# A change to a kernel

A Trainium2 kernel in raw Bass. Each change is traced through the code before it is run; then its result is given, and at the end why.

## The inputs

The reference program's inputs, by name, type and shape:

~~~text
x: float32 [8, 100, 256]
ctx_1024: float32 [8, 361, 256]
mask_Bx1x1xS2_bf1: bool [8, 1, 1, 361]
g_xattn: float32 [2]
g_ffn: float32 [2]
L0_xattn_Wq: float32 [256, 1024]
L0_xattn_Wkv: float32 [256, 2048]
L0_xattn_Wout: float32 [1024, 256]
L0_xattn_bout: float32 [256]
L0_ffn_w_ln1: float32 [256]
L0_ffn_Wq: float32 [256, 1024]
L0_ffn_Wkva: float32 [256, 64]
L0_ffn_Wkvb: float32 [32, 512]
L0_ffn_Wo: float32 [1024, 256]
L0_ffn_w_ln2: float32 [256]
L0_ffn_Wgate: float32 [256, 8]
L0_ffn_expert_bias: float32 [8]
L0_ffn_Wg: float32 [8, 256, 128]
L0_ffn_Wu: float32 [8, 256, 128]
L0_ffn_Wd: float32 [8, 128, 256]
L0_ffn_sWg: float32 [1, 256, 128]
L0_ffn_sWu: float32 [1, 256, 128]
L0_ffn_sWd: float32 [1, 128, 256]
L1_xattn_w_q: float32 [256, 256]
L1_xattn_b_q: float32 [256]
L1_xattn_w_k: float32 [256, 256]
L1_xattn_b_k: float32 [256]
L1_xattn_w_v: float32 [256, 256]
L1_xattn_b_v: float32 [256]
L1_xattn_w_o: float32 [256, 256]
L1_xattn_b_o: float32 [256]
L1_ffn_centroid: float32 [8, 256]
L1_ffn_Wg: float32 [8, 256, 684]
L1_ffn_bg: float32 [8, 684]
L1_ffn_W1: float32 [8, 256, 684]
L1_ffn_b1: float32 [8, 684]
L1_ffn_W2: float32 [8, 684, 256]
L1_ffn_b2: float32 [8, 256]
~~~

## The kernel

This version passes the check below. Parts that the changes do not touch are left out, as marked.

~~~python
from contextlib import ExitStack
import numpy as np
import concourse.bass as bass
from concourse import mybir
F32 = mybir.dt.float32
BF16 = mybir.dt.bfloat16
F32R = mybir.dt.float32r
U8 = mybir.dt.uint8
ALU = mybir.AluOpType
ACT = mybir.ActivationFunctionType
AX_X = mybir.AxisListType.X
B, S, D = 8, 100, 256
KV = 361
KVE = KV + KV % 2
T = B * S
P = 128
KD = D // P
HALF = T // 2
HB = HALF // S
H0, DH0 = 16, 64
TI0 = H0 * DH0 // P
NC = -(-KV // S)
NOPE = ROPE = LAT = 32
# ... lines 24 to 30 left out
CH = 121
CHS = [CH, CH, KV - 2 * CH]
NEG = -1.0e30
EPS = 1e-5
THETA = 100000.0
def program(nc, t):
    with ExitStack() as ctx:
        base = {}
        def sb(name, shape, dt=F32):
            base[name] = -(-nc.sbuf_base // 32) * 32
            return ctx.enter_context(nc.sbuf_tensor(name, shape, dt))
        def part(name, shape, region, at):
            return nc.alloc_sbuf_tensor_at(name, shape, F32R, offset=base[region] + 4 * at)
        TURN, MIX = 4, 8
        NPC = TURN + 3
        X = sb("X", [P, KD, T])
        Y = sb("Y", [P, KD, T])
        XC = sb("XC", [P, KD, T])
        SQ = sb("SQ", [P, KD, T])
        STD = sb("STD", [P, 2, HALF])
        CTX = sb("CTX", [P, 3, KD, KVE])
        RQ = sb("RQ", [P, 6400])
        RO = sb("RO", [P, 6400])
        RW = sb("RW", [P, 12640])
        RB = sb("RB", [P, 11400])
        WK = sb("WK", [P, 6, 400])
        IDN = sb("IDN", [P, P])
        AVG = sb("AVG", [P, P])
        HS = sb("HS", [P, TI0 * H0])
        CS = sb("CS", [P, 2, S])
        CM = sb("CM", [S, S])
        PAR = sb("PAR", [P, 8])
        RANK = sb("RANK", [S, 8])
        ONES = sb("ONES", [P, S])
        COLS = sb("COLS", [P, 16])
        G4 = sb("G4", [P, 4])
        TG = sb("TG", [P, 4])
        GB = sb("GB", [P, 4])
        SM0 = sb("SM0", [H0, 6, S])
        RT = sb("RT", [S, 14, B * 8])
        RTC = sb("RTC", [S, 8, B])
        EB = sb("EB", [S, 8])
        UNIT = sb("UNIT", [40, 8], F32R)
        B2E = sb("B2E", [40, D])
        SM1 = sb("SM1", [S, 3, 6])
        PS = ctx.enter_context(nc.psum_tensor("PS", [P, 8, 512], F32))
        def cut(region, at, n, parts=P):
            return region[0:parts, at:at + n]
        WQ0 = cut(RW, 0, 2048).rearrange("p (k c) -> p k c", k=KD)
        WKV0 = cut(RW, 2048, 4096).rearrange("p (k c) -> p k c", k=KD)
        WOUT0 = cut(RW, 6144, 2048).rearrange("p (t c) -> p t c", t=TI0)
        PROD = cut(RW, 8192, 1200).rearrange("p (s c) -> p s c", s=3)
        VSB = cut(RW, 9392, 1200).rearrange("p (s c) -> p s c", s=3)
        PV = cut(RW, 10592, 800).rearrange("p (s c) -> p s c", s=2)
        SE = cut(RW, 11392, 1200, H0).rearrange("p (s c) -> p s c", s=3)
        SPREAD = part("SPREAD", [H0, TI0, P], "SQ", 0)
        WKV0H = part("WKV0H", [P, KD, 2 * TI0 * P], "RB", 6912)
        WKV0L = part("WKV0L", [P, KD, 2 * TI0 * P], "RW", 2048)
        CTXH = part("CTXH", [P, 3, KD, KVE], "WK", 0)
        CTXL = part("CTXL", [P, 3, KD, KVE], "CTX", 0)
        OTH = part("OTH", [P, TI0, T], "RQ", 0)
        OTL = part("OTL", [P, TI0, T], "RO", 0)
        WOUT0H = part("WOUT0H", [P, TI0, D], "RW", 0)
        WOUT0L = part("WOUT0L", [P, TI0, D], "RW", 6144)
        PRODH = part("PRODH", [P, 4, HALF], "XC", 0)
        PRODL = part("PRODL", [P, 4, HALF], "Y", 0)
        HSR = part("HSR", [P, TI0 * H0], "RB", 3328 + 4 * HALF)
        SEH = part("SEH", [H0, 2, HALF], "RB", 3328)
        SEL = part("SEL", [H0, 2, HALF], "RB", 3328 + 2 * HALF)
        QT0 = cut(RQ, 0, TI0 * T).rearrange("p (t c) -> p t c", t=TI0)
        OT0 = cut(RO, 0, TI0 * T).rearrange("p (t c) -> p t c", t=TI0)
        WQT = cut(RB, 0, 2048).rearrange("p (t c) -> p t c", t=8)
        GKV = cut(RB, 2048, 1024).rearrange("p (t c) -> p t c", t=8)
        WKVA = cut(RB, 3072, 256).rearrange("p (k c) -> p k c", k=KD)
        WQA = cut(RB, 3328, 2048).rearrange("p (k c) -> p k c", k=KD)
        BDV = cut(RB, 5376, 512).rearrange("p (t c) -> p t c", t=4)
        WO0 = cut(RB, 5888, 1024).rearrange("p (t c) -> p t c", t=4)
        WOA = cut(RB, 6912, 1024).rearrange("p (t c) -> p t c", t=4)
        CK = cut(RB, 7936, 800)
        CK2 = cut(RB, 8736, 800)
        CKM = cut(RB, 0, 1600).rearrange("p (a c) -> p a c", a=2)
        CMB = cut(RB, 1600, S // 2, S).bitcast(BF16)
        IDNB = cut(RB, 1600 + S // 2, S // 2, S).bitcast(BF16)
        PT0 = cut(RB, 9536, 1600, S).rearrange("p (s c) -> p s c", s=2)
        LT = cut(RB, 11136, 256, S).rearrange("p (b c) -> p b c", b=B)
        QP = QT0
        UT = cut(RO, 0, 3200).rearrange("p (t c) -> p t c", t=4)
        SMB = cut(RO, 3200, 800, S).rearrange("p (s c) -> p s c", s=2)
        PB = cut(RO, 4000, 2400, S).rearrange("p (s c) -> p s c", s=3)
# ... lines 120 to 125 left out
        XH = part("XH", [P, KD, T], "RO", 0)
        XL = part("XL", [P, KD, T], "RO", KD * T)
        HTH = part("HTH", [P, 3, HALF], "RO", 2 * KD * T)
        HTL = part("HTL", [P, 3, HALF], "RO", 2 * KD * T + 3 * HALF)
        WTS = part("WTS", [40, T], "SQ", 0)
# ... lines 131 to 133 left out
        MKB = cut(RW, 9698, 2888, S).rearrange("p (b c) -> p b c", b=B)
        QCH = part("QCH", [P, KD, T], "RQ", 0)
        QCL = part("QCL", [P, KD, T], "RQ", KD * T)
        VP = cut(RQ, 3200, 3072, CH).rearrange("p (s a c d) -> p s a c d", s=2, a=2, c=3)
        KTH = [part("KTH0", [P, KD, KVE], "WK", 4 * HALF), part("KTH1", [P, KD, KVE], "XC", 0)]
        KTL = part("KTL", [P, 2, KD, KVE], "RW", 4480)
        QXH = part("QXH", [P, 2, KD, 8, S], "RO", 0)
        QXL = part("QXL", [P, 2, KD, 8, S], "RO", 3200)
        SMK = SQ[:, :, :].rearrange("p k c -> p (k c)")[0:S, 0:4 * KV].rearrange("p (s c) -> p s c", s=4)
        OT1 = Y
        PC = cut(RB, 8544, NPC * 3 * CH, S).rearrange("p (s c) -> p s c", s=NPC)
        PTC = WK[0:CH, 0:4, 0:3 * S]
        WEB = cut(RQ, 0, E1 * T).rearrange("p (e c) -> p e c", e=E1)
        CHUNK = 4 * CW1 + CT1 * D
        RING = RB[:, 0:2 * CHUNK].rearrange("p (s c) -> p s c", s=2)
        BIAS1 = cut(RW, 0, 2 * NCH1 * CT1)
        WEX = [cut(RW, 192 + 2 * CHUNK + j * T, T) for j in range(5)] + [Y[:, j, :] for j in range(2)]
        UNITX_IN = cut(RB, 8544, (E1 - 1) * P, 40)
        UNITX = part("UNITX", [40, (E1 - 1) * P], "RB", 8544 + (E1 - 1) * P)
        CENT = cut(RW, 96, 16).rearrange("p (k c) -> p k c", k=KD)
        CENT2 = cut(RW, 112, 16).rearrange("p (k c) -> p k c", k=KD)
        CSQ = cut(RW, 144, 8, S)
        CENTSQ = cut(RW, 128, 16).rearrange("p (k c) -> p k c", k=KD)
        RINGH = part("RINGH", [P, 2, CHUNK], "RW", 192)
        RINGL = part("RINGL", [P, 2, CHUNK], "RB", 0)
        B2H = part("B2H", [40, D], "RO", 5600)
        B2L = part("B2L", [40, D], "RO", 5600 + D)
        RTH = part("RTH", [S, B * 8], "RT", 11 * B * 8)
        RTX = RT[:, 6:11, :].rearrange("p a c -> p (a c)").rearrange("p (b c) -> p b c", c=40)
        SIL = WK[:, 0:3, :]
        HT = WK[:, 3:6, :]
        QS = WK[:, 0:3, :]
        SH = WK[:, 3:6, :]
# ... lines 167 to 196 left out
        sem = {n: ctx.enter_context(nc.semaphore(n)) for n in names}
        def half(n):
            return slice(n * HALF, (n + 1) * HALF)
        def tok(b):
            return slice(b * S, (b + 1) * S)
        NORM = [(X, XC, "layer"), (X, Y, "layer"), (Y, XC, 0), (Y, XC, 2), (X, XC, "layer"), (X, XC, "layer")]
        LAYER = {0: 0, 1: 1, 4: 2, 5: 3}
        SOURCE = [("", lambda n: 0), ("a_added_to_x", lambda n: 2 * n + 2), ("norm_done", lambda n: 2 + n + 1),
# ... lines 205 to 209 left out
        def ring(e):
            return expert(RING[:, e % 2, :])
        def expert(r):
            return (r[:, 0:2 * CW1].rearrange("p (k c) -> p k c", k=KD),
                    r[:, 2 * CW1:4 * CW1].rearrange("p (k c) -> p k c", k=KD),
                    r[:, 4 * CW1:CHUNK].rearrange("p (m c) -> p m c", m=CT1))
        def weights_of(which, tile):
            if which == 0:
                return WEB[:, tile, :]
            e = tile * P // HID1
            last = min((tile + 1) * P, E1 * HID1) - 1
            return WEB[:, e, :] if last // HID1 == e else WEX[e]
        def spreads(which):
            both = []
            for e in range(E1):
                both.append((UNIT[:, e:e + 1].to_broadcast([40, P]), WEB[:, e, :]))
                if which and e + 1 < E1:
                    both.append((UNITX[:, e * P:(e + 1) * P], WEX[e]))
            return both
        SPREADS = [E1, 2 * E1 - 1]
        def tile_of0(part_, e, down):
            gu, d = {"raw": (WGU0, WD0), "high": (WGU0H, WD0H), "low": (WGU0L, WD0L)}[part_]
            return d[:, e, :] if down else gu[:, :, e * I0:(e + 1) * I0]
        def tile_of(r, m, down):
            if down:
                return expert(r)[2][:, m, :]
            return r[:, 0:4 * CW1].rearrange("p (w c) -> p w c", w=4)[:, :, m * P:(m + 1) * P]
        W_PIECES = [9, 11, 13, 15]
        LAG0 = 3
        def key_bank(b, m):
            return 6 if b == 0 and m == 1 else 7
        def w_piece(w, i):
            return w[:, :, i * (TI0 // 2) * P:(i + 1) * (TI0 // 2) * P]
        SPLIT = CT1
        HEADS1 = [(ti, par, j) for ti in range(KD) for par in range(2) for j in range(4)]
        PARTS = [0, 1, 5, 6, 9, 10, 13]
        PIECES = [2, 7, 11, 14]
# ... lines 247 to 249 left out
            def load(dst, src, name):
                sp.dma_start(dst, src).then_inc(sem[name], 16)
# ... lines 252 to 262 left out
            def load_ctx(i):
                b = i % B
                if i >= 3:
                    j = i - 3
                    if j < B:
                        sp.wait_ge(sem["a_values_summed"], TI0 * (j + 1))
                    else:
                        sp.wait_ge(sem["c_values_summed"], 2 * (j - B + 1))
                load(CTX[:, i % 3, :, 0:KV], t["ctxT"][:, b, :, :], f"context_loaded{i % 3}")
# ... lines 272 to 288 left out
            def load_expert(e):
                g, u, d = ring(e)
                if e >= 2:
                    if N0 + 2 * CT1 * (e - 1) > 0:
                        sp.wait_ge(sem["down_summed"], N0 + 2 * CT1 * (e - 1))
                load(g, t["WG1"][e], f"chunk_loaded{e % 2}")
                load(u, t["WU1"][e], f"chunk_loaded{e % 2}")
                load(d, t["WD1"][e], f"chunk_loaded{e % 2}")
# ... lines 297 to 314 left out
        def _(pe):
            def mm(out, lhsT, rhs, start, stop):
                return pe.matmul(out, lhsT, rhs, start=start, stop=stop)
# ... lines 318 to 343 left out
                m.then_inc(sem["a_query_summed"], 1)
# ... lines 345 to 347 left out
            def sim(b, ti):
                i = TI0 * b + ti
                pe.wait_ge(sem["a_products_low_ready"], i + 1)
                if b > 1:
                    pe.wait_ge(sem["a_shifted"], b - 1)
                pe.wait_ge(sem["pads_set"], 4)
                out, heads = PS[0:H0, 2 + b % 2, 0:KVE], HSR[:, ti * H0:(ti + 1) * H0]
                mm(out, heads, PRODH[:, i % 4, 0:KVE], ti == 0, False)
                mm(out, heads, PRODL[:, i % 4, 0:KVE], False, ti == TI0 - 1).then_inc(sem["a_similarity_summed"], 1)
            def project_a(out, b, tile):
                cols = slice(tile * P, (tile + 1) * P)
                for k in range(KD):
                    mm(out, WKV0H[:, k, cols], CTXH[:, b % 3, k, :], k == 0, False)
                    mm(out, WKV0H[:, k, cols], CTXL[:, b % 3, k, :], False, False)
                    m = mm(out, WKV0L[:, k, cols], CTXH[:, b % 3, k, :], False, k == 1)
                return m
            def keys(b):
                pe.wait_ge(sem["a_context_low_ready"], b + 1)
                for ti in range(TI0):
                    i = TI0 * b + ti
                    if i > 1:
                        pe.wait_ge(sem["a_products_ready"], i - 1)
                    if 1 + ti // 4 > 0:
                        pe.wait_ge(sem["a_weights_low_ready"], 1 + ti // 4)
                    pe.wait_ge(sem["pads_set"], 3)
                    project_a(PS[:, i % 2, 0:KVE], b, ti).then_inc(sem["a_keys_summed"], 1)
                    if ti >= LAG0:
                        sim(b, ti - LAG0)
            def values(b):
                pe.wait_ge(sem["a_spread_rows_built"], 1)
                pe.wait_ge(sem["a_weights_low_ready"], 4)
                for ti in range(TI0):
                    i = TI0 * b + ti
                    if i > 1:
                        pe.wait_ge(sem["a_values_copied"], i - 1)
                    project_a(PS[:, 4 + i % 2, 0:KVE], b, TI0 + ti).then_inc(sem["a_values_summed"], 1)
                    if ti < LAG0 and b + 1 < B:
                        sim(b + 1, TI0 - LAG0 + ti)
                    pe.wait_ge(sem["a_probs_low_ready"], b + 1)
                    if i > 1:
                        pe.wait_ge(sem["a_weighted"], i - 1)
                    mm(PS[:, 6 + i % 2, 0:KVE], SPREAD[:, ti, :], SEH[:, b % 2, 0:KVE], True, False)
                    mm(PS[:, 6 + i % 2, 0:KVE], SPREAD[:, ti, :], SEL[:, b % 2, 0:KVE], False, True).then_inc(sem["a_weights_spread"], 1)
            def project_out_a(n, mo):
                pe.wait_ge(sem["a_output_weights_low_ready"], 2)
                if (HB, B - 1)[n] > 0:
                    pe.wait_ge(sem["a_heads_low_ready"], (HB, B - 1)[n])
                if n:
                    pe.wait_ge(sem["a_last_heads_low_ready"], 1)
                pe.wait_ge(sem["a_products_ready"], TI0 * B)
                out, cols = PS[:, 2 * n + mo, 0:HALF], slice(mo * P, (mo + 1) * P)
                for ti in range(TI0):
                    mm(out, WOUT0H[:, ti, cols], OTH[:, ti, half(n)], ti == 0, False)
                    mm(out, WOUT0H[:, ti, cols], OTL[:, ti, half(n)], False, False)
                    m = mm(out, WOUT0L[:, ti, cols], OTH[:, ti, half(n)], False, ti == TI0 - 1)
                m.then_inc(sem["a_output_summed"], 1)
            for b in range(B):
                keys(b)
                if b:
                    values(b - 1)
                else:
# ... lines 409 to 468 left out
            def turn(i):
                for q in range(2):
                    pe.wait_ge(sem[("b_probs_ready", "b_second_probs_ready")[q]], i + 1)
                    if 2 * i + q > 1:
                        pe.wait_ge(sem["b_turned_copied"], 2 * i + q - 1)
                    for x in range(4):
                        m = pe.transpose(PS[0:S, 4 + q, x * S:(x + 1) * S], PB[:, i % 3, (4 * q + x) * S:(4 * q + x + 1) * S],
                                         IDN[0:S, 0:S])
                    m.then_inc(sem["b_probs_turned"], 1)
            def mix(i):
                b, g = divmod(i, 2)
                pe.wait_ge(sem["b_turned_copied"], 2 * i + 2)
                if i > 1:
                    pe.wait_ge(sem["b_mixed_copied"], i - 1)
                for j in range(4):
                    at = (4 * (j % 2) + j // 2) * S
                    rhs = PT0[:, i % 2, at:at + 3 * S].rearrange("p (x c) -> p x c", c=S)[:, 0:3:2, :]
                    m = mm(PS[32 * j:32 * j + 32, 6 + i % 2, 0:2 * S], LT[:, b, :], rhs, True, True)
                m.then_inc(sem["b_heads_mixed"], 1)
# ... lines 488 to 502 left out
            def mixture(which, tiles):
# ... lines 504 to 522 left out
                def parts(i):
                    e, m_ = tiles[i // 2]
                    if which == 0:
                        gu = [tile_of0(part_, e, 0) for part_ in ("high", "low")]
                        d = [tile_of0(part_, e, 1) for part_ in ("high", "low")]
                    else:
                        gu = [tile_of(slots[:, e % 2, :], m_, 0) for slots in (RINGH, RINGL)]
                        d = [tile_of(slots[:, e % 2, :], m_, 1) for slots in (RINGH, RINGL)]
                    return gu, d
# ... lines 532 to 545 left out
                def down(i):
                    n = i % 2
                    hi, lo = parts(i)[1]
                    pe.wait_ge(sem["expert_weights_low_ready"], before + 2 * (i // 2) + 2)
                    pe.wait_ge(sem["hidden_low_ready"], first + i + 1)
                    for mo in range(KD):
                        out, cols = PS[:, 2 * n + mo, 0:HALF], slice(mo * P, (mo + 1) * P)
                        mm(out, hi[:, cols], HTH[:, i % 3, :], which == 0 and i < 2, False)
                        mm(out, hi[:, cols], HTL[:, i % 3, :], False, False)
                        m = mm(out, lo[:, cols], HTH[:, i % 3, :], False, i >= count - 2)
                    m.then_inc(sem["down_summed"], 1)
# ... lines 557 to 568 left out
                for i in range(2 * SPREADS[which]):
                    n = i % 2
                    pe.wait_ge(sem["router_turned_copied"], 2 * which + n + 1)
                    if i >= 4:
                        if SPREADS[0] * which + i // 2 > 1:
                            pe.wait_ge(sem[("router_spread_copied", "router_spread_copied_odd")[i % 2]], SPREADS[0] * which + i // 2 - 1)
                    mm(PS[:, i % 4, 0:HALF], spreads(which)[i // 2][0], WTS[:, half(n)], True, True).then_inc(sem["router_weights_spread"], 1)
                for i in range(2, count + 2):
                    if i < count:
# ... lines 578 to 645 left out
            def turn_p(i):
                pe.wait_ge(sem["c_probs_ready"], i + 1)
                if i > 2:
                    pe.wait_ge(sem["c_turned_copied"], i - 2)
                for c in range(3):
                    m = pe.transpose(PS[0:CH, 3 + i % 3, c * S:(c + 1) * S], PC[:, i % NPC, c * CH:(c + 1) * CH], IDN[0:S, 0:S])
                m.then_inc(sem["c_probs_turned"], 1)
            def mix_v(i):
                b, (ti, par, j) = i // 16, HEADS1[i % 16]
                pe.wait_ge(sem["c_turned_copied"], i + 1)
                if i % 16 == 0:
                    pe.wait_ge(sem["c_values_copied"], 4 * b + 4)
                    if b > 0:
                        pe.wait_ge(sem["c_mixed_copied"], b)
                for c in range(3):
                    at = ti * P + 32 * j
                    m = mm(PS[32 * j:32 * j + 32, 6, ti * S:(ti + 1) * S], VP[0:CHS[c], b % 2, par, c, at:at + 32],
                           PTC[0:CHS[c], i % 4, c * S:(c + 1) * S], par == 0 and c == 0, par == 1 and c == 2)
                m.then_inc(sem["c_heads_mixed"], 1)
# ... lines 665 to 687 left out
        def _(act):
# ... lines 689 to 707 left out
            def add_bias(name, first, col, gate, done, slots):
                for i in range(4):
                    n, mo = divmod(i, 2)
                    act.wait_ge(sem[name], i + 1)
                    if i == 0:
                        act.wait_ge(sem["gated_biases_ready"], 4)
                    act.activation(slots[i], PS[:, i, 0:HALF], ACT.Identity, bias=GB[:, col + mo:col + mo + 1],
                                       scale=TG[:, gate:gate + 1]).then_inc(sem[done], 1)
# ... lines 716 to 720 left out
            def context_hi(b):
                act.wait_ge(sem[f"context_loaded{b % 3}"], 16 * (b // 3 + 1))
                if TI0 * (b - 2) > 0:
                    act.wait_ge(sem["a_values_summed"], TI0 * (b - 2))
                act.copy(CTXH[:, b % 3, :, 0:KV], CTX[:, b % 3, :, 0:KV]).then_inc(sem["a_context_high_ready"], 1)
            for i in range(2 * TI0):
                ti, n = divmod(i, 2)
                act.wait_ge(sem["a_query_summed"], i + 1)
# ... lines 729 to 734 left out
            def exps(b):
                act.wait_ge(sem["a_shifted"], b + 1)
                if b > 0:
                    act.wait_ge(sem["a_weights_ready"], b)
                act.activation(SE[:, 0, :], SE[:, 0, :], ACT.Exp).then_inc(sem["a_exp_taken"], 1)
            def vcopy(b):
                act.wait_ge(sem["zeros_set"], 1)
                for ti in range(TI0):
                    i = TI0 * b + ti
                    act.wait_ge(sem["a_values_summed"], i + 1)
                    if i > 2:
                        act.wait_ge(sem["a_weighted"], i - 2)
                    act.copy(VSB[:, i % 3, 0:KV], PS[:, 4 + i % 2, 0:KV]).then_inc(sem["a_values_copied"], 1)
            def products_hi(b, tis):
                for ti in tis:
                    i = TI0 * b + ti
                    act.wait_ge(sem["a_products_ready"], i + 1)
                    if i > 3:
                        act.wait_ge(sem["a_similarity_summed"], i - 3)
                    act.copy(PRODH[:, i % 4, 0:KV], PROD[:, i % 3, 0:KV]).then_inc(sem["a_products_high_ready"], 1)
            def outs_hi(b):
                act.wait_ge(sem["a_heads_mixed"], TI0 * (b + 1))
                act.copy(OTH[:, :, tok(b)], OT0[:, :, tok(b)]).then_inc(sem["a_heads_high_ready"], 1)
# ... lines 758 to 767 left out
                    act.wait_ge(sem["a_query_summed"], 2 * TI0)
# ... lines 769 to 816 left out
            def turn_b(i):
                for q in range(2):
                    act.wait_ge(sem["b_probs_turned"], 2 * i + q + 1)
                    if i > 1:
                        act.wait_ge(sem["b_heads_mixed"], i - 1)
                    act.copy(PT0[:, i % 2, 4 * q * S:4 * (q + 1) * S], PS[0:S, 4 + q, 0:4 * S]).then_inc(sem["b_turned_copied"], 1)
            def mix_b(i):
                b, g = divmod(i, 2)
                act.wait_ge(sem["b_heads_mixed"], i + 1)
                act.copy(UT[:, 2 * g:2 * g + 2, tok(b)],
                             PS[:, 6 + i % 2, 0:2 * S].rearrange("p (t c) -> p t c", t=2)).then_inc(sem["b_mixed_copied"], 1)
# ... lines 828 to 835 left out
            def split_hi0(e):
                act.wait_ge(sem["moe0_weights_loaded"], 48)
                act.wait_ge(sem["b_output_summed"], 4)
                for down in range(2):
                    act.copy(tile_of0("high", e, down), tile_of0("raw", e, down)).then_inc(sem["expert_weights_high_ready"], 1)
            def split_hi(e, m):
                act.wait_ge(sem[f"chunk_loaded{e % 2}"], 48 * (e // 2 + 1))
                if N0 + 2 * CT1 * (e - 1) if e > 1 else N0 > 0:
                    act.wait_ge(sem["down_summed"], N0 + 2 * CT1 * (e - 1) if e > 1 else N0)
                if e:
                    act.wait_ge(sem["c_output_summed"], 4)
                for down in range(2):
                    act.copy(tile_of(RINGH[:, e % 2, :], m, down), tile_of(RING[:, e % 2, :], m, down)).then_inc(sem["expert_weights_high_ready"], 1)
            def mixture(which, tiles):
                first, count = (0, N0)[which], 2 * len(tiles)
                def gated(i):
                    act.wait_ge(sem["gate_summed"], first + i + 1)
                    if first + i > 2:
                        act.wait_ge(sem["hidden_ready"], first + i - 2)
                    bias = 0.0 if which == 0 else BIAS1[:, i // 2:i // 2 + 1]
                    act.activation(SIL[:, i % 3, :], PS[:, 4 + 2 * (i % 2), 0:HALF], ACT.Silu, bias=bias).then_inc(sem["gate_activated"], 1)
                for n in range(2):
                    act.wait_ge(sem["norm_done"], (6, 10)[which] + n + 1)
                    if which == 1:
                        act.activation(SQ[:, :, half(n)], XC[:, :, half(n)], ACT.Square).then_inc(sem["router_squares_ready"], 1)
                for n in range(2):
                    act.wait_ge(sem[("b_output_summed", "c_output_summed")[which]], 4)
                    act.copy(XH[:, :, half(n)], XC[:, :, half(n)]).then_inc(sem["x_high_ready"], 1)
                if which == 0:
                    split_hi0(0)
# ... lines 866 to 925 left out
            def exp_c(i):
                act.wait_ge(sem["c_maximum_found"], i + 1)
                if i + 1 > NPC:
                    act.wait_ge(sem["c_probs_turned"], i + 1 - NPC)
                if i > 5:
                    act.wait_ge(sem["c_sum_inverted"], i - 5)
                act.activation(PC[:, i % NPC, 0:KV], SMK[:, i % 4, :], ACT.Exp, bias=SM1[:, 0, i % 6:i % 6 + 1],
                                   scale=-1.0, accum_out=SM1[:, 1, i % 6:i % 6 + 1]).then_inc(sem["c_exp_taken"], 1)
            def turn_c(i):
                act.wait_ge(sem["c_probs_turned"], i + 1)
                if i > 3:
                    act.wait_ge(sem["c_heads_mixed"], i - 3)
                act.copy(PTC[:, i % 4, :], PS[0:CH, 3 + i % 3, 0:3 * S]).then_inc(sem["c_turned_copied"], 1)
# ... lines 939 to 957 left out
        def _(pool):
            pool.memset(VSB, 0.0).then_inc(sem["zeros_set"], 1)
            def outs_lo(b):
                pool.wait_ge(sem["a_heads_high_ready"], b + 1)
                low, raw, high = (a[:, :, tok(b)] for a in (OTL, OT0, OTH))
                pool.tensor_tensor(low, raw, high, ALU.subtract).then_inc(sem["a_heads_low_ready"], 1)
            for i in range(TI0 * B):
                pool.wait_ge(sem["a_products_high_ready"], i + 1)
                if i > 3:
                    pool.wait_ge(sem["a_similarity_summed"], i - 3)
                low, raw, high = PRODL[:, i % 4, 0:KV], PROD[:, i % 3, 0:KV], PRODH[:, i % 4, 0:KV]
                pool.tensor_tensor(low, raw, high, ALU.subtract).then_inc(sem["a_products_low_ready"], 1)
                b = i // TI0
                if i % TI0 == TI0 - 1 and b in (1, 2):
                    if b > 0:
                        pool.wait_ge(sem["a_output_weights_high_ready"], b)
                    tis = slice((b - 1) * TI0 // 2, b * TI0 // 2)
                    pool.tensor_tensor(WOUT0L[:, tis, :], WOUT0[:, tis, :], WOUT0H[:, tis, :], ALU.subtract).then_inc(sem["a_output_weights_low_ready"], 1)
                if i % TI0 == TI0 - 1 and b >= 2:
                    outs_lo(b - 2)
# ... lines 978 to 982 left out
            for i in range(16):
# ... lines 984 to 986 left out
                co = CS[:, 0, :].unsqueeze(1).to_broadcast([P, HB, S])
                pool.tensor_tensor(v(QP[:, tq, half(n)]), v(QS[:, i % 3, :]), co, ALU.mult).then_inc(sem["b_query_cosines"], 1)
            for i in range(2 * B):
                pool.wait_ge(sem["b_sums_inverted"], i + 1)
                p = PB[:, i % 3, 4 * S:8 * S].rearrange("p (h c) -> p h c", h=4)
                inv = RTC[:, 2 + 2 * (i % 2), 4:8].unsqueeze(2).to_broadcast([S, 4, S])
                pool.tensor_tensor(p, p, inv, ALU.mult).then_inc(sem["b_second_probs_ready"], 1)
            pool.wait_ge(sem["moe_added_to_x"], 4)
            pool.memset(PC[:, :, KV:3 * CH], 0.0).then_inc(sem["zeros_set"], 1)
            pool.memset(VP, 0.0).then_inc(sem["zeros_set"], 1)
            for b in range(B):
                for mo in range(KD):
# ... lines 999 to 1003 left out
                    for dst, src in ((QXH, QCH), (QXL, QCL)):
                        q = src[:, mo, tok(b)].unsqueeze(1).to_broadcast([P, 8, S])
                        pool.tensor_tensor(dst[:, b % 2, mo, :, :], q, one, ALU.mult).then_inc(sem["c_query_split"], 1)
        @block.vector
        def _(dve):
            chain = [0]
            def link(ins):
                chain[0] += 1
                ins.then_inc(sem["dve_step_done"], 1)
                dve.wait_ge(sem["dve_step_done"], chain[0])
            def norm(i):
                src, dst, kind = NORM[i]
                for n in range(2):
                    if kind == "layer":
                        li = LAYER[i]
                        dve.wait_ge(sem["norm_mean_summed"], 2 * li + n + 1)
                        mean = PS[:, 4 + n, 0:HALF].unsqueeze(1).to_broadcast([P, KD, HALF])
                        dve.tensor_tensor(XC[:, :, half(n)], src[:, :, half(n)], mean, ALU.subtract).then_inc(sem["norm_centred"], 1)
                for n in range(2):
                    dve.wait_ge(sem["norm_rstd_ready"], 2 * i + n + 1)
                    if kind == "layer":
                        dve.wait_ge(sem["norm_centred"], 2 * LAYER[i] + n + 1)
                        rstd = STD[:, n, :].unsqueeze(1).to_broadcast([P, KD, HALF])
                        dve.tensor_tensor(dst[:, :, half(n)], XC[:, :, half(n)], rstd, ALU.mult).then_inc(sem["norm_done"], 1)
                    else:
                        for k in range(KD):
# ... lines 1030 to 1037 left out
            dve.memset(RTX, 0.0).then_inc(sem["unit_rows_ready"], 1)
            dve.tensor_copy(UNIT[0:32, :], IDN[0:32, 0:8]).then_inc(sem["unit_rows_ready"], 1)
            dve.tensor_copy(UNIT[32:40, :], IDN[32:40, 32:40]).then_inc(sem["unit_rows_ready"], 1)
            dve.wait_ge(sem["unit_rows_ready"], 3)
            dve.tensor_copy(HSR[:, :], HS[:, :]).then_inc(sem["a_head_rows_rounded"], 1)
            dve.memset(PS[:, 0:2, KV:HALF], 0.0)
            dve.memset(PS[:, 6:8, KV:HALF], 0.0)
            dve.memset(PS[0:H0, 2:4, KV:HALF], NEG).then_inc(sem["psum_tails_set"], 1)
            dve.wait_ge(sem["zeros_set"], 1)
            zeros = VSB[:, 0, 0:3 * KD].rearrange("p (s k c) -> p s k c", s=3, k=KD)
            dve.tensor_copy(CTXH[:, :, :, KV:KVE], zeros).then_inc(sem["pads_set"], 1)
            dve.tensor_copy(CTXL[:, :, :, KV:KVE], zeros).then_inc(sem["pads_set"], 1)
            dve.wait_ge(sem["gates_ready"], 1)
            dve.wait_ge(sem["vectors_loaded"], 64)
            for i in range(4):
                gate, col = i // 2, (4, 12)[i // 2] + i % 2
                dve.tensor_tensor(GB[:, i:i + 1], COLS[:, col:col + 1], TG[:, gate:gate + 1], ALU.mult).then_inc(sem["gated_biases_ready"], 1)
            dve.wait_ge(sem["norm_variance_summed"], 2)
            dve.tensor_copy(SPREAD.rearrange("p t (a d) -> p (t a) d", d=DH0),
                                IDN[0:H0, 0:H0].unsqueeze(2).to_broadcast([H0, H0, DH0])).then_inc(sem["a_spread_rows_built"], 1)
            dve.tensor_scalar(PRODL[:, :, KV:KVE], VSB[:, 0, 0:4].unsqueeze(2), 0.0, None, ALU.add).then_inc(sem["pads_set"], 1)
            def context_lo(b):
                dve.wait_ge(sem["a_context_high_ready"], b + 1)
                low, raw, high = (a[:, b % 3, :, 0:KV] for a in (CTXL, CTX, CTXH))
                dve.tensor_tensor(low, raw, high, ALU.subtract).then_inc(sem["a_context_low_ready"], 1)
            context_lo(0)
            context_lo(1)
            for i in range(4):
                dve.wait_ge(sem["a_weights_high_ready"], i + 1)
                dve.tensor_tensor(w_piece(WKV0L, i), w_piece(WKV0, i), w_piece(WKV0H, i), ALU.subtract).then_inc(sem["a_weights_low_ready"], 1)
            dve.wait_ge(sem["a_query_summed"], 2 * TI0)
            dve.tensor_scalar(PRODH[:, :, KV:KVE], VSB[:, 0, 0:4].unsqueeze(2), NEG, None, ALU.add).then_inc(sem["pads_set"], 1)
            dve.wait_ge(sem["a_query_copied"], 2 * TI0)
            def products(b, tis):
                for ti in tis:
                    i = TI0 * b + ti
                    dve.wait_ge(sem["a_keys_summed"], i + 1)
                    if i > 2:
                        dve.wait_ge(sem["a_products_low_ready"], i - 2)
                    q = QT0[:, ti, tok(b)].unsqueeze(1).to_broadcast([P, NC, S])
                    k = PS[:, i % 2, 0:HALF].rearrange("p (c i) -> p c i", c=NC)
                    out = PROD[:, i % 3, :].rearrange("p (c i) -> p c i", c=NC)
                    dve.tensor_tensor(out, k, q, ALU.mult).then_inc(sem["a_products_ready"], 1)
            def softmax_a(b, step):
                s = PS[0:H0, 2 + b % 2, 0:HALF]
# ... lines 1083 to 1085 left out
                    link(dve.tensor_reduce(SM0[:, 0, :], s.rearrange("p (c i) -> p i c", c=NC), AX_X, ALU.max))
                elif step == 1:
                    top = SM0[:, 0, :].unsqueeze(1).to_broadcast([H0, NC, S])
                    if b > 0:
                        dve.wait_ge(sem["a_probs_low_ready"], b)
                    dve.tensor_tensor(e, s.rearrange("p (c i) -> p c i", c=NC), top, ALU.subtract).then_inc(sem["a_shifted"], 1)
                elif step == 2:
                    dve.wait_ge(sem["a_exp_taken"], b + 1)
                    link(dve.tensor_reduce(SM0[:, 1, :], SE[:, 0, :].rearrange("p (c i) -> p i c", c=NC), AX_X, ALU.add))
                elif step == 3:
                    link(dve.reciprocal(SM0[:, 2, :], SM0[:, 1, :]))
                elif step == 4:
                    inv = SM0[:, 2, :].unsqueeze(1).to_broadcast([H0, NC, S])
                    dve.tensor_tensor(SE[:, 1, :].rearrange("p (c i) -> p c i", c=NC), e, inv, ALU.mult).then_inc(sem["a_weights_ready"], 1)
                elif step == 5:
                    dve.wait_ge(sem["a_weights_ready"], b + 1)
                    if TI0 * (b - 1) > 0:
                        dve.wait_ge(sem["a_weights_spread"], TI0 * (b - 1))
                    dve.tensor_copy(SEH[:, b % 2, :], SE[:, 1, :]).then_inc(sem["a_probs_high_ready"], 1)
                else:
                    dve.wait_ge(sem["a_probs_high_ready"], b + 1)
                    dve.tensor_tensor(SEL[:, b % 2, :], SE[:, 1, :], SEH[:, b % 2, :], ALU.subtract).then_inc(sem["a_probs_low_ready"], 1)
            def weigh(b):
                for ti in range(TI0):
                    i = TI0 * b + ti
                    dve.wait_ge(sem["a_weights_spread"], i + 1)
                    dve.wait_ge(sem["a_values_copied"], i + 1)
                    if i > 1:
                        dve.wait_ge(sem["a_heads_mixed"], i - 1)
                    if i == 0:
                        dve.wait_ge(sem["zeros_set"], 1)
                    dve.tensor_tensor(PV[:, i % 2, :], PS[:, 6 + i % 2, 0:HALF], VSB[:, i % 3, :], ALU.mult).then_inc(sem["a_weighted"], 1)
                    dve.wait_ge(sem["a_weighted"], i + 1)
                    dve.tensor_reduce(OT0[:, ti, tok(b)], PV[:, i % 2, :].rearrange("p (c i) -> p i c", c=NC),
                                          AX_X, ALU.add).then_inc(sem["a_heads_mixed"], 1)
            for b in range(B):
                for ti in range(TI0):
                    products(b, [ti])
                    if b and ti < 7:
                        softmax_a(b - 1, ti)
# ... lines 1126 to 1133 left out
            low, raw, high = (a[:, :, tok(B - 1)] for a in (OTL, OT0, OTH))
            dve.tensor_tensor(low, raw, high, ALU.subtract).then_inc(sem["a_last_heads_low_ready"], 1)
            def add_to_x(name, done):
                for i in range(4):
                    n, mo = divmod(i, 2)
                    dve.wait_ge(sem[name], i + 1)
                    dve.tensor_tensor(X[:, mo, half(n)], X[:, mo, half(n)], WK[:, i, :], ALU.add).then_inc(sem[done], 1)
# ... lines 1141 to 1156 left out
            dve.tensor_copy(CMB, CM[:, :]).then_inc(sem["b_mask_rounded"], 1)
            dve.tensor_copy(IDNB, IDN[0:S, 0:S]).then_inc(sem["b_mask_rounded"], 1)
            for i in range(16):
                n, tq = divmod(i, 8)
# ... lines 1161 to 1169 left out
            def shift_b(i):
                dve.wait_ge(sem["b_scores_summed"], i + 1)
                s = PS[0:S, 2 * (i % 2):2 * (i % 2) + 2, 0:4 * S].rearrange("p a (x c) -> p a x c", x=4)
                out = SMB[:, i % 2, 0:4 * S].rearrange("p (x c) -> p x c", x=4)
                top = RTC[:, 6 + i % 2, :]
                link(dve.tensor_reduce(top.rearrange("p (a x) -> p a x", a=2), s, AX_X, ALU.max))
                if i > 1:
                    dve.wait_ge(sem["b_exp_taken"], i - 1)
                dve.tensor_scalar(RTC[:, 5 * (i % 2), 0:4], top[:, 4:8], -0.125, None, ALU.mult).then_inc(sem["b_maxima_found"], 1)
                dve.tensor_tensor(out, s[:, 0, :, :], top[:, 0:4].unsqueeze(2).to_broadcast([S, 4, S]),
                                      ALU.subtract).then_inc(sem["b_scores_shifted"], 1)
            def divide_b(i):
                dve.wait_ge(sem["b_exp_taken"], i + 1)
                p3 = PB[:, i % 3, :].rearrange("p (h c) -> p h c", h=8)
                if i > 1:
                    dve.wait_ge(sem["b_second_probs_ready"], i - 1)
                sums, inv = RTC[:, 1 + 2 * (i % 2), :], RTC[:, 2 + 2 * (i % 2), :]
                link(dve.tensor_reduce(sums[:, 0:4], p3[:, 0:4, :], AX_X, ALU.add))
                dve.reciprocal(inv, sums).then_inc(sem["b_sums_inverted"], 1)
                dve.wait_ge(sem["b_sums_inverted"], i + 1)
                dve.tensor_tensor(p3[:, 0:4, :], p3[:, 0:4, :], inv[:, 0:4].unsqueeze(2).to_broadcast([S, 4, S]),
                                      ALU.mult).then_inc(sem["b_probs_ready"], 1)
            for i in range(2 * B + 1):
                if i < 2 * B:
# ... lines 1194 to 1201 left out
            def router(which):
                def v(i):
                    return RT[:, i, :].rearrange("p (b e) -> p b e", b=B)
                def wide(a):
                    return a.unsqueeze(2).to_broadcast([S, B, 8])
                dve.wait_ge(sem["router_scores_summed"], which + 1)
                ps = PS[0:S, 0, 0:B * 8].rearrange("p (b e) -> p b e", b=B)
                if which == 0:
                    link(dve.tensor_tensor(v(0), ps, EB[:, :].unsqueeze(1).to_broadcast([S, B, 8]), ALU.add))
                    link(dve.tensor_reduce(RTC[:, 0, :], v(0), AX_X, ALU.max))
                    dve.tensor_tensor(v(0), v(0), wide(RTC[:, 0, :]), ALU.subtract).then_inc(sem["router_scores_shifted"], 1)
                    dve.wait_ge(sem["router_function_taken"], 1)
                else:
                    link(dve.tensor_tensor(v(0), ps, CSQ.unsqueeze(1).to_broadcast([S, B, 8]), ALU.add))
                    dve.tensor_scalar(RT[:, 0, :], RT[:, 0, :], 1e-12, None, ALU.max).then_inc(sem["router_scores_shifted"], 1)
                    dve.wait_ge(sem["router_function_taken"], 2)
                for c in range(2):
# ... lines 1219 to 1232 left out
                else:
                    dve.tensor_tensor(RTC[:, 2, :], RTC[:, 4, :], RTC[:, 3, :], ALU.subtract).then_inc(sem["router_scores_shifted"], 1)
                    dve.wait_ge(sem["router_function_taken"], 3)
                    link(dve.tensor_scalar(RTC[:, 5, :], RTC[:, 2, :], 1.0, None, ALU.add))
# ... lines 1237 to 1246 left out
                dve.tensor_copy(RTX[:, :, 0:8], high).then_inc(sem["router_weights_ready"], 1)
                dve.tensor_tensor(RTX[:, :, 32:40], v(13), high, ALU.subtract).then_inc(sem["router_weights_ready"], 1)
            def split_lo0(e):
                for down in range(2):
                    dve.wait_ge(sem["expert_weights_high_ready"], 2 * e + down + 1)
                    dve.tensor_tensor(tile_of0("low", e, down), tile_of0("raw", e, down), tile_of0("high", e, down),
                                          ALU.subtract).then_inc(sem["expert_weights_low_ready"], 1)
            def split_lo(e, m):
                for down in range(2):
                    dve.wait_ge(sem["expert_weights_high_ready"], 2 * (E0 + 1) + 2 * (CT1 * e + m) + down + 1)
                    raw, hi, lo = (tile_of(a[:, e % 2, :], m, down) for a in (RING, RINGH, RINGL))
                    dve.tensor_tensor(lo, raw, hi, ALU.subtract).then_inc(sem["expert_weights_low_ready"], 1)
            def mixture(which, tiles):
                first, fw = (0, N0)[which], (0, ROUTED0)[which]
                count = 2 * len(tiles)
                def hidden_lo(i):
                    dve.wait_ge(sem["hidden_high_ready"], first + i + 1)
                    h = [a[:, i % 3, :] for a in (HTL, HT, HTH)]
                    dve.tensor_tensor(h[0], h[1], h[2], ALU.subtract).then_inc(sem["hidden_low_ready"], 1)
                for n in range(2):
                    dve.wait_ge(sem["x_high_ready"], 2 * which + n + 1)
                    dve.tensor_tensor(XL[:, :, half(n)], XC[:, :, half(n)], XH[:, :, half(n)], ALU.subtract).then_inc(sem["x_low_ready"], 1)
                if which == 0:
                    split_lo0(0)
# ... lines 1271 to 1276 left out
                else:
                    dve.wait_ge(sem["output_bias_high_ready"], 1)
                    dve.tensor_tensor(B2L[:, :], B2E[:, :], B2H[:, :], ALU.subtract).then_inc(sem["output_bias_low_ready"], 1)
                def gate_up(i):
                    dve.wait_ge(sem["up_summed"], first + i + 1)
                    dve.wait_ge(sem["gate_activated"], first + i + 1)
                    if first + i > 2:
                        dve.wait_ge(sem["hidden_low_ready"], first + i - 2)
                    col = NCH1 * CT1 + i // 2
                    b1 = 0.0 if which == 0 else BIAS1[:, col:col + 1]
                    dve.scalar_tensor_tensor(HT[:, i % 3, :], PS[:, 5 + 2 * (i % 2), 0:HALF], b1,
                                                 SIL[:, i % 3, :], ALU.add, ALU.mult).then_inc(sem["hidden_ready"], 1)
                gate_up(0)
                gate_up(1)
# ... lines 1291 to 1293 left out
                for i in range(count):
# ... lines 1295 to 1298 left out
                    if which == 1 or i < ROUTED0:
                        dve.wait_ge(sem["hidden_ready"], first + i + 1)
                        if i < 2:
                            if SPREADS[0] * which + SPREADS[which] > 0:
                                dve.wait_ge(sem["router_spread_copied"], SPREADS[0] * which + SPREADS[which])
                            if SPREADS[0] * which + SPREADS[which] > 0:
                                dve.wait_ge(sem["router_spread_copied_odd"], SPREADS[0] * which + SPREADS[which])
                        dve.tensor_tensor(h, h, weights_of(which, i // 2)[:, half(n)], ALU.mult).then_inc(sem["hidden_weighed"], 1)
                    if which == 0 and i == 10:
                        dve.wait_ge(sem["mask_loaded"], 16)
                        link(dve.tensor_copy(MKB.rearrange("p b c -> p (b c)"), MK8.bitcast(U8)))
                    if which == 0 and i == 12:
                        dve.tensor_scalar(MKB.rearrange("p b c -> p (b c)"), MKB.rearrange("p b c -> p (b c)"),
                                              -NEG, NEG, ALU.mult, ALU.add).then_inc(sem["mask_ready"], 1)
                    if i:
                        hidden_lo(i - 1)
# ... lines 1315 to 1319 left out
                for i in range(4):
# ... lines 1321 to 1323 left out
                    if which == 0:
                        link(dve.tensor_tensor(Y[:, mo, half(n)], ps, Y[:, mo, half(n)], ALU.add))
                        dve.scalar_tensor_tensor(x, Y[:, mo, half(n)], TG[:, 2:3], x, ALU.mult, ALU.add).then_inc(sem["moe_added_to_x"], 1)
                    else:
                        dve.scalar_tensor_tensor(x, ps, TG[:, 3:4], x, ALU.mult, ALU.add).then_inc(sem["moe_added_to_x"], 1)
            mixture(0, TILES0)
            dve.tensor_scalar(KTL[:, :, :, KV:KVE].rearrange("p s m c -> p (s m c)"), AVG[:, 0:4], 0.0, None,
                                  ALU.mult).then_inc(sem["c_pads_set"], 1)
            dve.tensor_scalar(KTH[0][:, :, KV:KVE], AVG[:, 0:2].unsqueeze(2), 0.0, None, ALU.mult).then_inc(sem["c_pads_set"], 1)
            def keys_lo(b, ti):
                dve.wait_ge(sem["c_keys_copied"], 2 * b + ti + 1)
                if b >= 2:
                    dve.wait_ge(sem["c_scores_summed"], 16 * (b - 1))
                dve.scalar_tensor_tensor(KTL[:, b % 2, ti, 0:KV], PS[:, key_bank(b, ti), 0:KV], COLS[:, 8 + ti:9 + ti],
                                             KTH[b % 2][:, ti, 0:KV], ALU.add, ALU.subtract).then_inc(sem["c_keys_low_ready"], 1)
            norm(4)
            keys_lo(0, 0)
            keys_lo(0, 1)
            for i in range(4):
                n, mo = divmod(i, 2)
                dve.wait_ge(sem["c_query_summed"], i + 1)
                bias = COLS[:, 6 + mo:7 + mo]
                dve.tensor_scalar(QCH[:, mo, half(n)], PS[:, i, 0:HALF], bias, None, ALU.add).then_inc(sem["c_query_copied"], 1)
                dve.wait_ge(sem["c_query_copied"], i + 1)
                dve.scalar_tensor_tensor(QCL[:, mo, half(n)], PS[:, i, 0:HALF], bias, QCH[:, mo, half(n)],
# ... lines 1349 to 1352 left out
            def top(i):
                b = i // 16
                dve.wait_ge(sem["c_scores_summed"], i + 1)
                if i > 3:
                    dve.wait_ge(sem["c_exp_taken"], i - 3)
                dve.tensor_tensor_reduce(SMK[:, i % 4, :], PS[0:S, i % 3, 0:KV], MKB[:, b, :], -0.25, -2.0 * NEG,
                                             ALU.add, ALU.min, SM1[:, 0, i % 6:i % 6 + 1]).then_inc(sem["c_maximum_found"], 1)
            def over(i):
                dve.wait_ge(sem["c_exp_taken"], i + 1)
                dve.reciprocal(SM1[:, 2, i % 6:i % 6 + 1], SM1[:, 1, i % 6:i % 6 + 1]).then_inc(sem["c_sum_inverted"], 1)
                dve.wait_ge(sem["c_sum_inverted"], i + 1)
                if i == 0:
                    dve.wait_ge(sem["zeros_set"], 3)
                dve.tensor_scalar(PC[:, i % NPC, 0:KV], PC[:, i % NPC, 0:KV], SM1[:, 2, i % 6:i % 6 + 1], None,
                                      ALU.mult).then_inc(sem["c_probs_ready"], 1)
            def outs(b):
                dve.wait_ge(sem["c_heads_mixed"], 16 * (b + 1))
                for ti in range(KD):
                    ins = dve.tensor_scalar(OT1[:, ti, tok(b)], PS[:, 6, ti * S:(ti + 1) * S],
                                            COLS[:, 10 + ti:11 + ti], None, ALU.add)
                ins.then_inc(sem["c_mixed_copied"], 1)
# ... lines 1374 to 1390 left out
def _rope_tables():
    freqs = (np.float32(1.0) / np.float32(THETA) ** (np.arange(0, ROPE, 2, dtype=np.float32) / np.float32(ROPE)))
    ang = np.outer(np.arange(S, dtype=np.float32), freqs.astype(np.float32)).astype(np.float32)
    tables = np.zeros((P, 2, S), np.float32)
    for p in range(P):
        r = p % 64 - NOPE
        if r < 0:
            tables[p, 0] = 1.0
        else:
            tables[p, 0] = np.cos(ang[:, r // 2])
            tables[p, 1] = np.sin(ang[:, r // 2]) * (-1.0 if r % 2 == 0 else 1.0)
    return tables
def kernel(**inputs):
# ... lines 1404 to 1407 left out
    def rows(w):
        return np.ascontiguousarray(w.reshape(-1, P, w.shape[-1]).transpose(1, 0, 2))
    def col(v):
        return v.reshape(KD, P).T
# ... lines 1412 to 1419 left out
    for ti in range(TI0):
# ... lines 1421 to 1426 left out
    arrays["rank"] = np.tile(np.arange(8, 0, -1, dtype=f), (S, 1))
# ... lines 1428 to 1447 left out
        lo = 64 * (h % 2)
# ... lines 1449 to 1455 left out
    def experts(name, shared):
        w = np.concatenate([a[name], a[shared]], 0)
        return w
# ... lines 1459 to 1464 left out
    def padded(w):
        return np.concatenate([w, np.zeros((rows1 - E1 * HID1,) + w.shape[1:], f)])
# ... lines 1467 to 1483 left out
    for name, v in arrays.items():
        arrays[name] = v = np.ascontiguousarray(v)
        t[name] = nc.dram_tensor(name, v.shape, mybir.dt.from_np(v.dtype), kind="ExternalInput").ap()
    t["outT"] = nc.dram_tensor("outT", (P, KD, T), F32, kind="ExternalOutput").ap()
# ... lines 1488 to 1492 left out
~~~

## The check

Each version is built for the chip and then run in the instruction-level simulator with its race detector on. The run must end, and the outputs must be finite and agree with the reference within bounds. A version can fail by a data race, a semaphore race, a deadlock, NaN or inf, wrong values, a read of memory that it has not written, or a refusal by the build. The simulator fills memory that was never written with NaN and refuses most reads of bytes that still belong to an earlier tile. The race detector takes semaphore waits and drains, with what follows from them, as order. Queue order serves between TensorE's matmuls and transposes, except in the row-tile case below; on another engine it does not order a compute instruction's write after an earlier compute instruction's read, whatever the distance. It also counts as data races, when nothing orders them, two engines on one PSUM bank and 32-partition quadrant, reads included; two matmuls from different row tiles of one tiling mode into one bank and quadrant; and two Pool instructions in which different Q7 cores both read or both write the same 16 partitions, the cores being counted from each operand's start partition. A wait on an engine's compute instruction covers its earlier compute instructions. Most reads of SBUF or PSUM bytes last written under another tensor's name are refused, padding included.

## Change 1, to the kernel above

~~~diff
--- before.py
+++ after.py
@@ -83,7 +83,7 @@
         VSB = cut(RW, 9392, 1200).rearrange("p (s c) -> p s c", s=3)
         PV = cut(RW, 10592, 800).rearrange("p (s c) -> p s c", s=2)
         SE = cut(RW, 11392, 1200, H0).rearrange("p (s c) -> p s c", s=3)
-        SPREAD = part("SPREAD", [H0, TI0, P], "SQ", 0)
+        SPREAD = part("SPREAD", [32 + H0, TI0, P], "SQ", 0)
         WKV0H = part("WKV0H", [P, KD, 2 * TI0 * P], "RB", 6912)
         WKV0L = part("WKV0L", [P, KD, 2 * TI0 * P], "RW", 2048)
         CTXH = part("CTXH", [P, 3, KD, KVE], "WK", 0)
@@ -95,8 +95,7 @@
         PRODH = part("PRODH", [P, 4, HALF], "XC", 0)
         PRODL = part("PRODL", [P, 4, HALF], "Y", 0)
         HSR = part("HSR", [P, TI0 * H0], "RB", 3328 + 4 * HALF)
-        SEH = part("SEH", [H0, 2, HALF], "RB", 3328)
-        SEL = part("SEL", [H0, 2, HALF], "RB", 3328 + 2 * HALF)
+        SES = part("SES", [32 + H0, 2, HALF], "RB", 3328)
         QT0 = cut(RQ, 0, TI0 * T).rearrange("p (t c) -> p t c", t=TI0)
         OT0 = cut(RO, 0, TI0 * T).rearrange("p (t c) -> p t c", t=TI0)
         WQT = cut(RB, 0, 2048).rearrange("p (t c) -> p t c", t=8)
@@ -374,7 +373,7 @@
                     if ti >= LAG0:
                         sim(b, ti - LAG0)
             def values(b):
-                pe.wait_ge(sem["a_spread_rows_built"], 1)
+                pe.wait_ge(sem["a_spread_rows_built"], 3)
                 pe.wait_ge(sem["a_weights_low_ready"], 4)
                 for ti in range(TI0):
                     i = TI0 * b + ti
@@ -386,8 +385,7 @@
                     pe.wait_ge(sem["a_probs_low_ready"], b + 1)
                     if i > 1:
                         pe.wait_ge(sem["a_weighted"], i - 1)
-                    mm(PS[:, 6 + i % 2, 0:KVE], SPREAD[:, ti, :], SEH[:, b % 2, 0:KVE], True, False)
-                    mm(PS[:, 6 + i % 2, 0:KVE], SPREAD[:, ti, :], SEL[:, b % 2, 0:KVE], False, True).then_inc(sem["a_weights_spread"], 1)
+                    mm(PS[:, 6 + i % 2, 0:KVE], SPREAD[:, ti, :], SES[:, b % 2, 0:KVE], True, True).then_inc(sem["a_weights_spread"], 1)
             def project_out_a(n, mo):
                 pe.wait_ge(sem["a_output_weights_low_ready"], 2)
                 if (HB, B - 1)[n] > 0:
@@ -1053,8 +1051,10 @@
                 gate, col = i // 2, (4, 12)[i // 2] + i % 2
                 dve.tensor_tensor(GB[:, i:i + 1], COLS[:, col:col + 1], TG[:, gate:gate + 1], ALU.mult).then_inc(sem["gated_biases_ready"], 1)
             dve.wait_ge(sem["norm_variance_summed"], 2)
-            dve.tensor_copy(SPREAD.rearrange("p t (a d) -> p (t a) d", d=DH0),
-                                IDN[0:H0, 0:H0].unsqueeze(2).to_broadcast([H0, H0, DH0])).then_inc(sem["a_spread_rows_built"], 1)
+            rows_ = SPREAD.rearrange("p t (a d) -> p (t a) d", d=DH0)
+            for lo, n, c in ((0, 32, 0), (32, H0, 32)):
+                dve.tensor_copy(rows_[lo:lo + n], IDN[lo:lo + n, c:c + H0].unsqueeze(2).to_broadcast([n, H0, DH0])).then_inc(sem["a_spread_rows_built"], 1)
+            dve.tensor_scalar(SES[0:32, :, :], XC[0:32, :, 0:HALF], 0.0, None, ALU.mult).then_inc(sem["a_spread_rows_built"], 1)
             dve.tensor_scalar(PRODL[:, :, KV:KVE], VSB[:, 0, 0:4].unsqueeze(2), 0.0, None, ALU.add).then_inc(sem["pads_set"], 1)
             def context_lo(b):
                 dve.wait_ge(sem["a_context_high_ready"], b + 1)
@@ -1101,10 +1101,12 @@
                     dve.wait_ge(sem["a_weights_ready"], b + 1)
                     if TI0 * (b - 1) > 0:
                         dve.wait_ge(sem["a_weights_spread"], TI0 * (b - 1))
-                    dve.tensor_copy(SEH[:, b % 2, :], SE[:, 1, :]).then_inc(sem["a_probs_high_ready"], 1)
+                    if b == 0:
+                        dve.wait_ge(sem["a_spread_rows_built"], 3)
+                    dve.tensor_copy(SES[0:H0, b % 2, :], SE[:, 1, :]).then_inc(sem["a_probs_high_ready"], 1)
                 else:
                     dve.wait_ge(sem["a_probs_high_ready"], b + 1)
-                    dve.tensor_tensor(SEL[:, b % 2, :], SE[:, 1, :], SEH[:, b % 2, :], ALU.subtract).then_inc(sem["a_probs_low_ready"], 1)
+                    dve.tensor_tensor(SES[32:32 + H0, b % 2, :], SE[:, 1, :], SES[0:H0, b % 2, :], ALU.subtract).then_inc(sem["a_probs_low_ready"], 1)
             def weigh(b):
                 for ti in range(TI0):
                     i = TI0 * b + ti
~~~

### Trace

1. The hunks.
- SPREAD grows from 16 to 48 partitions at SQ+0, same 1024 columns.
- SEH and SEL give way to SES, 48 partitions by [2, 400], at RB floats 3328..4127. HSR stays at 4928.
- `values`: the wait on `a_spread_rows_built` goes from 1 to 3.
- `values`: two matmuls with K=16 become one with K=48 into bank 6 + i % 2, start and stop both True.
- DVE setup: two copies build SPREAD. A new `tensor_scalar` reads XC[0:32, :, 0:400], multiplies by 0.0 and writes SES[0:32].
- `softmax_a` step 5: a new wait for 3 at b == 0, output SES[0:16]. Step 6: output SES[32:48].

2. SPREAD contents. Is every row the matmul reads written? The first copy covers rows 0..31 from IDN[0:32, 0:16]: identity in rows 0..15, zeros in 16..31. The second covers rows 32..47 from IDN[32:48, 32:48], again an identity. All 8*128 columns are written, as (t a) = 16 and d = 64. Rows 0..47 are complete.

3. SES contents. Slot b % 2, rows 0..15 hold the high part, rows 32..47 the low part, and rows 16..31 zero from the new `tensor_scalar`, provided XC is finite. The sum over K=48 is spread*high + 0 + spread*low, the same product as the two former matmuls. Bank 6 or 7 gets 362 columns with start True; columns 362..399 keep their memset zeros. Values agree.

4. Space and neighbours. SES ends at 3328 + 800 = 4128, below HSR at 4928. SPREAD's 1024 columns lie inside SQ's 1600. Rows 16..47 of SQ are newly overwritten; `dve.wait_ge(sem["norm_variance_summed"], 2)` precedes that, so the variance matmuls that read SQ, and the squares behind them, are done.

5. Operands. Step 6 reads SE and SES[0:16], both starting in quadrant 0, and writes quadrant 2's predecessor, start partition 32. The Trainium skill's VectorE page names differing start quadrants of two SBUF inputs as the danger; here the inputs agree. The K=48 operands both start at partition 0. The TensorE operands stay F32R, and SES is written through F32R outputs.

6. Counts on `a_spread_rows_built`. Increments: 1, 2 from the copies, 3 from the zeroing. All are on DVE. PE waits for 3, and so does DVE at b == 0 before its first SES[0:16] write, which closes write-after-write with the zeroing of both slots. No later increment exists in the printed lines.

7. Reuse of a slot. At b = 2, slot 0 is rewritten after `a_weights_spread` >= 8*(2-1) = 8, so values(0) has read it. At b = 7 the wait is 48, covering batch 5 in slot 1. Step 6 runs behind the same wait in DVE's queue. At b = 0 and 1 no PE read of the slot precedes. The last trip closes the same way.

8. Who wrote XC before the new read? No call of norm(0) is printed, but the query needs `norm_done` and DVE then waits for `a_query_summed`; no printed DVE line between the RTX memset and that wait is such a call. It therefore lies in the left-out lines before `dve.memset(RTX, 0.0)`. The later `dve.wait_ge(sem["unit_rows_ready"], 3)` is met by DVE's own instructions and covers norm(0)'s earlier writes. The bytes carry the name XC and are finite. The read itself is sound.

9. Who writes XC's bytes after the new read? `PRODH = part("PRODH", [P, 4, HALF], "XC", 0)`. ACT's writes come after `a_products_ready`, set by later DVE instructions, and a wait on those covers the earlier read. That pair closes.

10. DVE itself also writes there: `dve.tensor_scalar(PRODH[:, :, KV:KVE], ...)`, floats 361, 761, 1161 and 1561 on all partitions. XC[0:32, :, 0:400] covers floats 0..399 and 800..1199. The two share floats 361 and 1161 on partitions 0..31. Is the pad write ordered after the XC read?

11. The waits between them on DVE are `a_context_high_ready` 1 and 2, `a_weights_high_ready` 1..4 and `a_query_summed` 16.
- `context_hi(0)` and `context_hi(1)` wait only for `context_loaded`, a DMA.
- The weight pieces and query copies are partly unseen. The printed query-copy wait is on `a_query_summed`.
- The query matmuls are unseen too. They need the norm output and weights, produced before the new instruction.
- The first printed PE wait on a later DVE step is `a_context_low_ready` in `keys`, behind the query in PE's order. `pads_set` >= 3 and 4 also come in `keys` and `sim`.
No printed line leads from the zeroing's completion to the pad write.

12. Does `a_spread_rows_built` help? Its waits are in `values` and in step 5 of softmax_a(0), which runs during b = 1. Both come after the pad write. The `dve_step_done` chain has no `link` in this stretch either.

13. Could queue order serve? The check's detector does not let DVE's queue order a write after an earlier read, whatever the distance. The passing code respects that: step 1 waits for `a_probs_low_ready` before DVE overwrites SE[:, 0]. Formerly the last DVE reads of XC were norm(0)'s, covered by `unit_rows_ready`. The new read falls after that wait and is uncovered.

14. Remaining place: the PRODL pad write just after goes to Y, which the new read does not touch. The SES region's later reuse as WQA sits behind left-out waits; PE's reads there are still signalled by `a_weights_spread`.

15. Weighing. Arithmetic, rows, counts and slot reuse hold. The one fault found is the unordered XC read by the zeroing against DVE's PRODH pad write on floats 361 and 1161. It depends on no timing, only on the missing wait; an unseen dependency of the query on a later DVE step could close it, though none is suggested. The forecast is a data race reported at the PRODH pad write.

Verdict before the run: it fails with a data race (chance of passing: 17 in 100).

### Result

The version failed with a data race.

~~~text
RaceCondition: Single-core race (core 0)
WRITE(PRODH_58) without proper synchronization with prior op READ(XC) which is DVE instruction #20, but this WRITE is only synchronized with DVE instructions through #7.
Prior Instruction I-10364 : DVE TensorScalarPtr out=[dt.float32r@SES_61_set:[[800, 32], [1, 800]]] in=[dt.float32@XC_set:[[1600, 32], [800, 2], [1, 400]], 0] op0=AluOpType.mult reverse0=False op1=AluOpType.bypass reverse1=False apply_transpose=False is_tensor_scalar_addr=False is_scalar_tensor_tensor=False is_tensor_tensor_scan=False negate_second_output=False  update:S[a_spread_rows_built]++1
Current Instruction I-10379 : DVE TensorScalarPtr wait:S[a_query_summed]>=16 out=[dt.float32r@PRODH_58_set+361:[[1600, 128], [400, 4]]] in=[dt.float32@RW_set+9392:[[12640, 128], [1, 4]], -1000000000000000000000000000000] op0=AluOpType.add reverse0=False op1=AluOpType.bypass reverse1=False apply_transpose=False is_tensor_scalar_addr=False is_scalar_tensor_tensor=False is_tensor_tensor_scan=False negate_second_output=False  update:S[pads_set]++1
~~~

## Trying a fix

Steps 10 to 13 found it: prior op #20 is the SES zeroing reading XC, the current write is the PRODH pad at +361, step 400, synchronized only through #7. The pad needs a wait on the zeroing's own third `a_spread_rows_built` increment.

~~~diff
--- before.py
+++ after.py
@@ -1067,4 +1067,5 @@
                 dve.tensor_tensor(w_piece(WKV0L, i), w_piece(WKV0, i), w_piece(WKV0H, i), ALU.subtract).then_inc(sem["a_weights_low_ready"], 1)
             dve.wait_ge(sem["a_query_summed"], 2 * TI0)
+            dve.wait_ge(sem["a_spread_rows_built"], 3)
             dve.tensor_scalar(PRODH[:, :, KV:KVE], VSB[:, 0, 0:4].unsqueeze(2), NEG, None, ALU.add).then_inc(sem["pads_set"], 1)
             dve.wait_ge(sem["a_query_copied"], 2 * TI0)
~~~

The wait for 3 needs both SPREAD copies and the zeroing, all earlier in DVE's queue, so it cannot deadlock and it orders the XC read before the pad write. No count or space changes. ACT's PRODH writes already follow later DVE products. The remaining risk is a hidden fault in the K=48 matmul's rows or in left-out loads that later reuse the SES bytes; the printed rows and slot waits hold, so a pass is likely. Chance of passing: 90 in 100.

The patched version passed the check.

The pass confirms that a wait on the third `a_spread_rows_built` increment orders the XC read before the pad write, and the check finds no second fault; the patched version was not run on a chip. It removes the reported race, keeps the K=48 matmul and leaves the steps between read and pad unheld. The b == 0 wait in step 5, later in DVE's program, now repeats it and could go.

## Why change 1 failed

The deciding rule is the check's: DVE queue order does not place a write after an earlier read. Before the change, the pad write was protected by the `unit_rows_ready` wait for 3, under which norm(0)'s XC accesses likely fall.

Likely only the checker objects: the Trainium skill's PSUM page calls VectorE's queue strict FIFO, and seven DVE operations stand between read and write.

The trace in hindsight. The forecast was right, and steps 10 to 13 decided it. Step 8 inferred from left-out lines that norm(0) runs before the `RTX` memset; likely four norm instructions, the memset and two `UNIT` copies make exactly the seven that the message counts. Step 11 left open whether the unseen query code depends on a later DVE step; the message settles that it does not. Step 7's 48 is right: 8 * (7 - 1), covering batches 0 to 5.

To carry over. When an instruction is given a convenient finite source to multiply by zero, list every alias that later overwrites that source. For each overwrite, same-engine pad writes included, find a wait that covers the new read; a wait standing before the new read does not.
